# A change to a kernel

A Trainium2 kernel in raw Bass. Each change is traced through the code before it is run; then its result is given, and at the end why.

## The inputs

From the reference program:

~~~python
kernel_name = 'mk_conv_preact_d2_conv_nchw64_r2_24f79a'
~~~

The reference program's inputs, by name, type and shape:

~~~text
x: float32 [32, 32, 56, 56]
L0_conv_w: float32 [32, 32, 3, 3]
L0_conv_gamma: float32 [32]
L0_conv_beta: float32 [32]
L0_conv_bn_mean: float32 [32]
L0_conv_bn_var: float32 [32]
L1_conv_wp_a: float32 [18, 32, 3, 3]
L1_conv_bp_a: float32 [18]
L1_conv_wc_a: float32 [32, 32, 3, 3]
L1_conv_w1_a: float32 [32, 32, 1, 1]
L1_conv_b1_a: float32 [32]
L1_conv_wp_p: float32 [18, 32, 3, 3]
L1_conv_bp_p: float32 [18]
L1_conv_wc_p: float32 [32, 32, 3, 3]
L1_conv_w1_p: float32 [32, 32, 1, 1]
L1_conv_b1_p: float32 [32]
L1_conv_w0: float32 [32, 32, 5, 5]
L1_conv_b0: float32 [32]
~~~

## The kernel

This version passes the check below. Parts that the changes do not touch are left out, as marked.

~~~python
import numpy as np
import concourse.bass as bass
from concourse import mybir
from contextlib import ExitStack
F32 = mybir.dt.float32
BF16 = mybir.dt.bfloat16
U32 = mybir.dt.uint32
ALU = mybir.AluOpType
ACT = mybir.ActivationFunctionType
AX = mybir.AxisListType
B, C, H, W = 32, 32, 56, 56
KW = W // 2 + 1
IMG = H * W
TAPS = 9
NB = 2
QB = 4
NQ = B // QB
PB = 2
PH = PB * H
ZP = 60
SPX = H * KW
DENSE = {2: (0, 7, 14, 21, 29), 3: (0, 7)}
DC = {n: cuts[-1] for n, cuts in DENSE.items()}
BATCHES = [(n, cuts[i], cuts[i + 1]) for n, cuts in DENSE.items() for i in range(len(cuts) - 1)]
NBAT = NB * len(BATCHES)
SUNITS = NBAT * TAPS
NMAX = max(w1 - w0 for _, w0, w1 in BATCHES) * H
DPX = {2: 0, 3: DC[2] * H}
DPXS = DPX[3] + DC[3] * H
HY = 15
HC = 16 * C
GPX, QPX = {}, 0
# ... lines 33 to 36 left out
TABLES = sorted(GPX)
NT = NB * len(TABLES)
T = -(-QPX // 128)
NK = NB * T
BUFS = 7
SETS = 7
assert NK % BUFS == 0 and T % SETS == 0
OFF = 2 * TAPS
PT = OFF + C
PTP = 64
ROW = KW * C
TX, TY = H + 1, KW + 1
CELLS = TX * TY
CELL = 4 * C
CG = 4
NG = C // CG
RB = 7
RFILLS = H // RB
RPX = RB * W
CFILLS = RFILLS // 2
EPS_GN = 1e-5
EPS_SPEC = 1e-8
LEVELS = 15.0
MAGIC = float(2 ** 23)
PI = float(np.pi)
TWO_PI_HI = 6.28125
TWO_PI_LO = float(2 * np.pi - 6.28125)
PI_BELOW = 3.1415925
KWG = -(-KW // 4)
O_COLS = [0, 7, 14, 22, KW]
OFILLS = len(O_COLS) - 1
WCOLS = W + 1
W_CUTS = [round(i * WCOLS / 16) for i in range(17)]
FAR = -2.0 ** 100
Z = [(7, 0, 9)] * KWG
FO, FT = [(34, 0, 40)] * OFILLS, [(12, 0, 16)] * OFILLS
RECIP = [(0, 15, 16)] * 4
PIECES = {
    ("l0", 0): [(0, 3, 60), (0, 26, 26), (0, 20, 20), (0, 2, 14), (0, 8, 8), (0, 20, 20), (0, 20, 20), (0, 34, 36)]
    + [(17, 6, 24)] * RFILLS + [(0, 6, 8)],
    ("l0", 1): [(0, 26, 26), (0, 20, 20), (0, 2, 14), (0, 8, 8), (0, 20, 20), (0, 0, 80)],
    ("fft", 0): [(0, 3, 70)] + [(15, 0, 17)] * 8 + [(17, 0, 20)] * 4 + [(0, 0, 20), (0, 0, 20)],
    ("fft", 1): [(0, 23, 24), (0, 11, 12)] + RECIP + [(0, 11, 12), (0, 11, 12), (0, 11, 24), (0, 6, 8)] + RECIP
    + [(0, 11, 12)] * 6 + [(0, 11, 12), (0, 6, 8), (0, 11, 14)],
    ("fft", 2): Z + FO + FT + [(0, 0, 10)],
    ("fft", 3): Z + FO + FT + [(0, 0, 10)],
    ("dense", 2): Z + FO + FT + [(8, 0, 10)] * PB + [(0, 16, 18)],
    ("dense", 3): Z + FO + FT + [(8, 0, 10)] * PB + [(0, 16, 18)],
    ("fields", 0): [(0, 10, 12), (0, 10, 20), (0, 16, 18), (0, 0, 18), (0, 16, 18)],
    ("load", 0): [(0, 0, 1)],
    ("index0", 0): [(0, 1, 60), (0, 8, 10), (0, 6, 8), (0, 11, 12), (0, 11, 12), (0, 8, 10), (0, 17, 18),
                    (0, 18, 20), (0, 18, 20), (0, 16, 18)],
    ("back", 0): [(0, 2, 100), (0, 11, 12), (0, 11, 12), (0, 21, 22), (0, 21, 22), (0, 11, 14), (0, 0, 60),
                  (0, 11, 12), (0, 21, 22), (0, 21, 22), (0, 13, 14), (0, 11, 12), (0, 11, 12), (0, 4, 6)],
    ("back", 1): [(20, 0, 23)] * (NG // 2) + [(20, 0, 23)] * (NG // 2) + [(12, 0, 14)] * 16,
    ("back", 2): [(66, 0, 70)] * CFILLS,
    ("back", 3): [(0, 17, 20), (0, 17, 20), (0, 0, 60)],
}
PIECES[("index1", 0)] = PIECES[("index0", 0)]
FIRST = [("index1", 0, 0)]
BACK = [(name, step, -1) for name in ("back0", "back1") for step in range(4)]
FRONT = [("l0", 0, 1), ("l0", 1, 1), ("fft0", 0, 1), ("fft0", 1, 1), ("fft0", 2, 1), ("fft0", 3, 1),
         ("fields", 0, 1), ("fft1", 0, 1), ("fft1", 1, 1), ("fft1", 2, 1), ("index0", 0, 1)]
LAST = [("load", 0, 1), ("fft1", 3, 1)]
PROLOGUE = [("l0", 0), ("l0", 1), ("fft0", 0), ("fft0", 1), ("fft0", 2), ("fft0", 3), ("fields", 0), ("load", 0),
            ("fft1", 0), ("fft1", 1), ("fft1", 2), ("index0", 0), ("fft1", 3)]
EPILOGUE = [("back0", 0), ("back0", 1), ("back0", 2), ("back0", 3),
            ("back1", 0), ("back1", 1), ("back1", 2), ("back1", 3)]
UNIT, SLOT, SUM = (44, 29), (0, 31), (50, 4)
KEEP = 66
def pieces(name, step):
    if name[:3] == "fft":
        return PIECES[("dense" if name == "fft0" and step >= 2 else "fft", step)]
    return PIECES[(name[:4] if name[:4] == "back" else name, step)]
def order(has_back, has_front):
    steps = FIRST + (BACK if has_back else []) + (FRONT if has_front else [])
    last = LAST if has_front else []
    pe, ve = SUNITS * UNIT[0] + NK // SETS * SUM[0], SUNITS * UNIT[1] + NK * SLOT[1] + NK // SETS * SUM[1]
    for n, s, _ in steps + last:
        pe, ve = pe + sum(p[0] for p in pieces(n, s)), ve + sum(p[1] for p in pieces(n, s))
    out, at = [], {"pe": 0, "ve": 0, "unit": 0, "slot": 0, "sum": 0, "put": 0}
    def add(kind, n, cost):
        out.append((kind, n))
        at["pe"], at["ve"] = at["pe"] + cost[0], at["ve"] + cost[1]
    def unit():
        add("unit", at["unit"], UNIT)
        at["unit"] += 1
        if at["slot"] >= (at["sum"] + 1) * SETS:
            add("sum", at["sum"], (SUM[0], 0))
            at["sum"] += 1
    def slot():
        full = at["slot"] >= (at["sum"] + 1) * SETS
        if full:
            add("sum", at["sum"], (SUM[0], 0))
            at["sum"] += 1
        add("slot", at["slot"], SLOT)
        at["slot"] += 1
        if at["put"] < at["sum"]:
            add("put", at["put"], (0, SUM[1]))
            at["put"] += 1
    def fill(share):
        while at["pe"] + at["ve"] < share * (pe + ve) and at["unit"] + at["slot"] < SUNITS + NK:
            if at["unit"] == SUNITS or at["slot"] < pace * at["pe"] / pe:
                slot()
            else:
                unit()
    whole = sum(p[2] for n, s, _ in steps for p in pieces(n, s))
    rest = sum(p[2] for n, s, _ in last for p in pieces(n, s))
    pe_last = sum(p[0] for n, s, _ in last for p in pieces(n, s))
    pace = KEEP * pe / (pe - pe_last) if last else NK
    done = 0
    for name, step, ahead in steps + last:
        if name == "load":
            while at["unit"] < SUNITS:
                unit()
        for i, p in enumerate(pieces(name, step)):
            out.append(("piece", (name, step, ahead, i)))
            at["pe"], at["ve"] = at["pe"] + p[0], at["ve"] + p[1]
            done += p[2]
            if at["slot"] < NK:
                fill(done / (whole + rest))
    while at["slot"] < NK or at["unit"] < SUNITS:
        slot() if at["slot"] < NK else unit()
    if at["sum"] < NK // SETS:
        add("sum", at["sum"], SUM)
    add("put", at["put"], SUM)
    out.append(("store", 0))
    return out
GROUPS, LEAD = 3, 3
def pe_events(has_back, has_front):
    work, fill, events, slots = 0, 0, [], []
    for kind, n in order(has_back, has_front):
        if kind == "unit":
            events.append((work + UNIT[0] // 3, "unit", unit_uses(n) + 1))
            events.append((work + UNIT[0], "unit", unit_uses(n) + 2))
            work += UNIT[0]
        elif kind == "sum":
            work += SUM[0]
        elif kind == "slot":
            slots.append(work)
        elif kind == "piece":
            cost = pieces(n[0], n[1])[n[3]][0]
            if cost:
                work += cost
                events.append((work, "fill", fill))
                fill += 1
    assert fill == quad_fills(has_back, has_front)
    return events, slots, work
def gather_pace(has_back, has_front):
    events, slots, _ = pe_events(has_back, has_front)
    pace = []
    for k in range(LEAD, NK):
        lo, hi = slots[k - LEAD], slots[k - LEAD + 1]
        row = []
        for g in range(GROUPS):
            seen = [e for e in events if e[0] <= lo + g * (hi - lo) / GROUPS]
            row.append(seen[-1][1:] if seen else None)
        pace.append(row)
    return [[None] * GROUPS] * LEAD + pace
OFF_FILLS = KWG + 2 * OFILLS
FILLS = {("l0", 0): RFILLS, ("fft0", 0): 8 + 4, ("fft0", 2): OFF_FILLS + PB, ("fft0", 3): OFF_FILLS + PB,
         ("fft1", 0): 8 + 4, ("fft1", 2): OFF_FILLS, ("fft1", 3): OFF_FILLS}
for _n in ("back0", "back1"):
    FILLS |= {(_n, 1): NG // 2 + NG // 2 + 16, (_n, 2): CFILLS}
def closes(s):
    return ([s // TAPS - 1] if s and s % TAPS == 0 else []) + ([NBAT - 1] if s == SUNITS - 1 else [])
def unit_fills(s):
    return 4 + 2 * len(closes(s))
QUAD_USES = sum(unit_fills(s) for s in range(SUNITS)) // 2
def unit_uses(s):
    return sum(unit_fills(i) for i in range(s)) // 2
def fills(name, step):
    return FILLS.get((name, step), 0)
def quad_fills(has_back, has_front):
    steps = FIRST + (BACK if has_back else []) + (FRONT + LAST if has_front else [])
    return sum(fills(n, s) for n, s, _ in steps)
PROLOGUE_FILLS = sum(fills(n, s) for n, s in PROLOGUE)
PAIRS = (1, 0)
OFF_DMAS = [sum(n in GPX for n in range(p * PB, (p + 1) * PB)) + 1 for p in PAIRS]
TABLE_DMAS = [4 * sum(n in GPX for n in range(p * PB, (p + 1) * PB)) for p in PAIRS]
LOADS = 1 + 4 * NB * PB
DVE_L0, DVE_FFT, DVE_IDX, DVE_BACK = 21, 13, 11, 10
ACT_BACK = 2
def build(nc, a):
    x_rows = a["x"].rearrange("b c h w -> (b c) (h w)")
    out_rows = a["out"].rearrange("b c h w -> (b c) (h w)")
    x1_d = nc.dram_tensor("x1_d", (B * C, IMG), F32, kind="Internal").ap()
    xg_d = nc.dram_tensor("xg_d", (B, C, H, W), F32, kind="Internal").ap()
    table_d = nc.dram_tensor("table_d", (2 * NT * CELLS, CELL), F32, kind="Internal").ap()
    off_d = nc.dram_tensor("off_d", (NB, 128 * T, OFF), F32, kind="Internal").ap()
    point_d = nc.dram_tensor("point_d", (NB, B * H, ROW), F32, kind="Internal").ap()
    def_d = nc.dram_tensor("def_d", (NB, 128 * T * C), F32, kind="Internal").ap()
    samp_d = nc.dram_tensor("samp_d", (2, NB, PB, H, KW * C), F32, kind="Internal").ap()
    table_v = table_d.rearrange("(s x y) k -> s x y k", s=2 * NT, x=TX)
    ctx = ExitStack()
    with ctx:
        def sb(name, shape, dt=F32):
            return ctx.enter_context(nc.sbuf_tensor(name, shape, dt))
        def sem(name):
            return ctx.enter_context(nc.semaphore(name))
# ... lines 237 to 271 left out
        gath = sb("gath", [128, BUFS, TAPS * CELL])
        idx_all = sb("idx_all", [128, NK, TAPS], U32)
        wgt = sb("wgt", [128, NK, TAPS, 4])
        xt = sb("xt", [128, SETS, TAPS * C])
        deform = sb("deform", [128, NK, C])
        US = 18100
        u = sb("u", [128, US])
        u_late = u[:, 9200:12000]
        def areas():
            at = [0]
            def take(parts, n):
                at[0] += n
                assert at[0] <= US, at[0]
                return u[0:parts, at[0] - n:at[0]]
            return take
# ... lines 287 to 305 left out
        s_z = take(128, KW * PB * ZP).rearrange("p (w b h) -> p w b h", w=KW, b=PB)
        assert KW * PB * ZP <= 4 * ROW
        s_zr = s_z.rearrange("p w b h -> p (w b) h")
        s_t = take(2 * PTP, OFILLS * 4 * PH).rearrange("p (i n) -> p i n", i=OFILLS)
# ... lines 310 to 319 left out
        k_z = u[:, 0:PB * 60 * WCOLS].rearrange("p (b h w) -> p b h w", b=PB, h=60)
        assert PB * 60 * WCOLS <= 5 * 2 * ROW
        k_o = u[0:PB * C, 5 * 2 * ROW:5 * 2 * ROW + IMG]
        k_ri = take(PH, 2 * ROW).rearrange("p (r g n) -> p r g n", r=2, g=NG)
# ... lines 324 to 327 left out
        ring = [ctx.enter_context(nc.psum_tensor(f"ring{i}", [128, 512], F32)) for i in range(2)]
        pair = [ctx.enter_context(nc.psum_tensor(f"pair{i}", [128, 512], F32)) for i in range(2)]
        ps_x, ps_y, ps_acc = (ctx.enter_context(nc.psum_tensor(n, [128, 512], F32))
                              for n in ("ps_x", "ps_y", "ps_acc"))
        ps_def = ctx.enter_context(nc.psum_tensor("ps_def", [128, 512], F32))
# ... lines 333 to 400 left out
        weighted = sem("weighted")
# ... lines 402 to 404 left out
        def_out = sem("def_out")
        def wait(eng, s, n):
            if not (isinstance(n, int) and n <= 0):
                eng.wait_ge(s, n)
        def chained(eng, s, per, inst):
            n = [0]
            def link(ins=None):
                if ins is None:
                    assert n[0] == per, (s, n[0], per)
                    return
                n[0] += 1
                ins.then_inc(s, 1)
                eng.wait_ge(s, inst * per + n[0])
            return link
        def stage_no(q, name):
            order = ("back0", "back1", "l0", "fft0", "fft1")
            if name not in order:
                return None
            n = order.index(name)
            if isinstance(q, int) and q <= 0:
                return 3 * (q + 1) + n - 2
            if isinstance(q, int) and q == NQ:
                return 5 * NQ - 2 + n
            return q * 5 + 1 + n
        def full(eng, b0, n):
            wait(eng, ring_full[n % 2], b0 + n // 2 + 1)
            return ring[n % 2]
        def free(eng, b0, n):
            wait(eng, ring_free[n % 2], b0 + n // 2)
            return ring[n % 2]
        def pair_filled(eng, b0, n):
            eng.wait_ge(pair_full[n % 2], b0 + n // 2 + 1)
            return pair[n % 2]
        def pair_freed(eng, b0, n):
            wait(eng, pair_free[n % 2], b0 + n // 2)
            return pair[n % 2]
        FX, FK = 0, 8
        FZ, FO, FT, FD = 0, KWG, KWG + OFILLS, KWG + 2 * OFILLS
        BY, BA, BZ, BO = 0, NG // 2, NG, 0
        def walk(q, has_back, has_front, stage, unit, slot, products, put, store):
            done = PROLOGUE_FILLS
            if not (isinstance(q, int) and q == 0):
                done = done + quad_fills(False, True) + (q - 1) * quad_fills(True, True)
            at = None
            for kind, n in order(has_back, has_front):
                if kind == "piece":
                    name, step, ahead, i = n
                    if i == 0:
                        at = stage(name, q + ahead, step, stage_no(q, name), done // 2)
                        done = done + fills(name, step)
                    next(at, None)
                elif kind == "unit":
                    unit(q, n)
                elif kind == "slot":
                    slot(q, n)
                elif kind == "sum":
                    products(q, n)
                elif kind == "put":
                    put(q, n)
                else:
                    store(q)
        def nothing(q, n=0):
            pass
        def program(eng, stage, unit=nothing, slot=nothing, products=nothing, put=nothing, store=nothing):
            done = 0
            for name, step in PROLOGUE:
                for _ in stage(name, 0, step, stage_no(-1, name), done // 2):
                    pass
                done += fills(name, step)
            walk(0, False, True, stage, unit, slot, products, put, store)
            with eng.Fori(1, NQ - 1) as q:
                walk(q, True, True, stage, unit, slot, products, put, store)
            walk(NQ - 1, True, False, stage, unit, slot, products, put, store)
            done += quad_fills(False, True) + (NQ - 2) * quad_fills(True, True)
            done += quad_fills(True, False)
            for name, step in EPILOGUE:
                for _ in stage(name, NQ - 1, step, stage_no(NQ, name), done // 2):
                    pass
                done += fills(name, step)
        block = ctx.enter_context(nc.Block())
        @block.gpsimd
        def _(pool):
            pool.wait_ge(zeroed, NT * 16)
            def quad(q, has_back, has_front):
                pace = gather_pace(has_back, has_front)
                done = PROLOGUE_FILLS
                if has_back:
                    done = done + quad_fills(False, True) + (q - 1) * quad_fills(True, True)
                last = None
                for k in range(NK):
                    if k % T == 0:
                        pool.wait_ge(index_done, q * NB + k // T + 1)
                        pool.sem_inc(turn[0], 1)
                    pool.wait_ge(xt_ready, q * NK + (BUFS - LEAD if k < LEAD else 0) + k + 1)
                    pool.sem_inc(turn[0], 1)
                    for n in range(TAPS):
                        point = pace[k][n // (TAPS // GROUPS)]
                        if n % (TAPS // GROUPS) == 0 and point and point != last:
                            last = point
                            if point[0] == "unit":
                                pool.wait_ge(pair_full[0], q * QUAD_USES + point[1])
                            else:
                                pool.wait_ge(ring_full[point[1] % 2], done // 2 + point[1] // 2 + 1)
                            pool.sem_inc(turn[0], 1)
                        pool.indirect_dma_start(
                            gath[:, k % BUFS, n * CELL:(n + 1) * CELL], None, table_d[:, :],
                            bass.IndirectOffsetOnAxis(idx_all[:, k, n:n + 1], 0)).then_inc(gathered[k % BUFS], 16)
            quad(0, False, True)
            with pool.Fori(1, NQ - 1) as q:
                quad(q, True, True)
            quad(NQ - 1, True, False)
        @block.sync
        def _(sp):
# ... lines 518 to 523 left out
            for tile, name in loads:
                sl = tuple(slice(None) for _ in tile.shape)
                sp.dma_start(tile[sl], a[name]).then_inc(consts_in, 16)
            sp.dma_start(raw_w, a["w_l0"]).then_inc(consts_in, 16)
# ... lines 528 to 535 left out
            for i in range(half):
                sp.dma_start(table_v[half + i], zt).then_inc(zeroed, 16)
            assert 128 * T == QPX
            sp.wait_ge(setup_out, 32)
            def stage(name, f, step, no, b0):
                if name == "l0":
                    if step == 0:
                        if not (isinstance(f, int) and f == 0):
                            sp.dma_start(l_x, x_rows[bass.ds(f * 128, 128), :]).then_inc(x_in, 16)
                        return
# ... lines 546 to 554 left out
                    sp.sem_inc(stage_open, 1)
                elif name[:3] == "fft":
                    th = int(name[3])
                    pr = PAIRS[th]
                    first = f * QB + pr * PB
                    if step == 0:
                        for b in range(PB):
                            sp.dma_start(s_x[b * H:(b + 1) * H].rearrange("p (c w) -> p c w", c=C),
                                         xg_d[bass.ds(first + b, 1)].rearrange("b c h w -> h (b c) w"))\
                                .then_inc(xg_in, 16)
                    elif step == 1:
                        for _ in range(16):
                            yield
                        for br in range(NB):
# ... lines 569 to 573 left out
                            for b in range(PB):
# ... lines 575 to 577 left out
                                for half in range(2):
                                    for par in range(2):
# ... lines 580 to 583 left out
                                        sp.dma_start(dst.rearrange("s x y k -> (s x) y k"),
                                                     src.rearrange("p (j k) -> p j k", j=TY // 2))\
                                            .then_inc(table_out[br], 16)
                    else:
                        br = step - 2
                        last = FT + OFILLS - 1
                        for _ in range(OFF_FILLS):
                            yield
                        sp.wait_ge(ring_free[last % 2], b0 + last // 2 + 1)
                        sp.sem_inc(turn[2], 1)
                        def store_off(px, part, w0):
                            n = H * (KW - w0)
                            sp.dma_start(off_d[br, px:px + n, :].rearrange("(p w) o -> p w o", w=KW - w0),
                                         s_off[br][part:part + H, w0:, :]).then_inc(off_out[br], 16)
# ... lines 598 to 603 left out
                        if step == 3:
# ... lines 605 to 607 left out
                            for i in range(NB):
                                sp.wait_ge(table_out[i], f * (16 * sum(TABLE_DMAS)) + 16 * sum(TABLE_DMAS[:th + 1]))
                                sp.sem_inc(turn[2], 1)
                                sp.wait_ge(off_out[i], f * (16 * sum(OFF_DMAS)) + 16 * sum(OFF_DMAS[:th + 1]))
                                sp.sem_inc(turn[2], 1)
                            if pr == 1:
                                for b in range(PB):
                                    sp.wait_ge(ring_free[(FD + b) % 2], b0 + (FD + b) // 2 + 1)
                            sp.sem_inc(stage_open, 1)
                elif name == "load":
                    sp.wait_ge(tab_ready, f * NB + NB)
                    sp.sem_inc(turn[2], 1)
# ... lines 620 to 636 left out
                    sp.sem_inc(turn[2], 1)
                elif name[:5] == "index":
                    br = int(name[5])
                    i = f * 2 + br
                    sp.wait_ge(table_out[br], f * (16 * sum(TABLE_DMAS)) + 16 * sum(TABLE_DMAS))
                    sp.sem_inc(turn[2], 1)
                    sp.wait_ge(off_out[br], f * (16 * sum(OFF_DMAS)) + 16 * sum(OFF_DMAS))
                    sp.sem_inc(turn[2], 1)
                    wait(sp, index_done, i)
                    sp.sem_inc(turn[2], 1)
                    sp.dma_start(n_pos, off_d[br].rearrange("(p t) o -> p t o", t=T)).then_inc(off_in, 16)
                elif name[:4] == "back":
                    pr = int(name[4])
                    m = f * 2 + pr
                    rows = f * 128 + pr * PB * C
                    if step == 0:
# ... lines 653 to 671 left out
                        sp.dma_start(k_x, x1_d[bass.ds(rows, PB * C), :]).then_inc(x1_in, 16)
                    elif step == 3:
                        yield
                        sp.wait_ge(sum_ready, m * 2 + 2)
# ... lines 676 to 678 left out
                        sp.sem_inc(stage_open, 1)
            def unit(f, s):
                for i in closes(s):
                    br, (n, w0, w1) = i // len(BATCHES), BATCHES[i % len(BATCHES)]
                    sp.wait_ge(samp_ready, f * NBAT + i + 1)
                    sp.sem_inc(turn[2], 1)
                    sp.dma_start(samp_d[bass.ds(f % 2, 1), br, n - PB, :, w0 * C:w1 * C]
                                 .rearrange("a h n -> (a h) n"), samp_s[:, i % 2, 0:(w1 - w0) * C])\
                        .then_inc(samp_out[i % 2], 16)
            def store(f):
                sp.wait_ge(def_ready, f * (NK // SETS) + NK // SETS)
                sp.sem_inc(turn[2], 1)
                for br in range(NB):
                    sp.dma_start(def_d[br].rearrange("(p n) -> p n", p=128),
                                 deform[:, br * T:(br + 1) * T, :].rearrange("p t c -> p (t c)"))\
                        .then_inc(def_out, 16)
            program(sp, stage, unit=unit, store=store)
        @block.tensor
        def _(pe):
            pe.wait_ge(consts_in, 16 * 20)
            pe.wait_ge(setup_dve, 1)
            nc.tensor.matmul(ps_def[:, 0:1], ones[:, :], small[:, 0:1], start=True, stop=True)\
                .then_inc(setup_sum, 1)
            def stage(name, f, step, no, b0):
                if step == 0 and no is not None:
                    wait(pe, stage_open, no)
                if name == "l0":
# ... lines 706 to 710 left out
                    for r in range(RFILLS):
# ... lines 712 to 718 left out
                        yield
                elif name[:3] == "fft":
                    th = int(name[3])
                    m = f * 2 + th
# ... lines 723 to 846 left out
            def part(s):
                n, w0, w1 = BATCHES[s // TAPS % len(BATCHES)]
                return s // (len(BATCHES) * TAPS), n - PB, DPX[n] + w0 * H, (w1 - w0) * H
            def place(f, s, axis):
# ... lines 851 to 854 left out
                if axis == 0:
                    wait(pe, clamp_ready, f * SUNITS + s)
                    nc.tensor.matmul(ps_x[:, 0:size], x_sel[:, at * 128:(at + 1) * 128],
                                     field[:, lo:lo + size], start=True, stop=True).then_inc(px_full, 1)
                else:
                    wait(pe, relu_ready, f * (4 * SUNITS) + 4 * s)
                    nc.tensor.matmul(ps_y[:, 0:size], y_sel[:, at:at + 1].broadcast_to([128, 128]),
                                     field[:, lo:lo + size], start=True, stop=True).then_inc(py_full, 1)
            def weighted_sum(f, s):
                br, b, lo, size = part(s)
                base = f * QUAD_USES + unit_uses(s)
                tap = s % TAPS
                if tap == 0:
                    wait(pe, acc_copied, f * NBAT + s // TAPS)
                pe.wait_ge(pair_free[0], base + 2)
                pe.wait_ge(pair_free[1], base + 2)
                for j in range(4):
                    ins = nc.tensor.matmul(ps_acc[j * C:(j + 1) * C, 0:size], w_samp[:, br, tap, :],
                                           prod[:, s % 2, j, 0:size], start=(tap == 0), stop=(tap == TAPS - 1))
                ins.then_inc(folded, 1)
            def put_out(f, i, base, n):
                nb, w0, w1 = BATCHES[i % len(BATCHES)]
                pe.wait_ge(acc_copied, f * NBAT + i + 1)
                for r in range(2):
                    bank = pair_freed(pe, base, n + r)
                    cols = range(4 * r, min(4 * r + 4, w1 - w0))
                    for w in cols:
                        ins = nc.tensor.matmul(bank[0:H, (w - 4 * r) * C:(w - 4 * r + 1) * C],
                                               samp_t[:, w * H:(w + 1) * H], fold[:, :], start=True, stop=True)
                    ins.then_inc(pair_full[(n + r) % 2], 1)
            def unit(f, s):
                br, b, lo, size = part(s)
                base = f * QUAD_USES + unit_uses(s)
                if s == 0:
                    place(f, s, 0)
                    place(f, s, 1)
                pe.wait_ge(clamp_ready, f * SUNITS + (s + 1))
                for j in range(4):
                    if j == 2 and s:
                        weighted_sum(f, s - 1)
                    bank = pair_freed(pe, base, j)
                    nc.tensor.matmul(bank[:, 0:size], tab[:, b * NB + br, j * 128:(j + 1) * 128],
                                     clamp_x[:, s % 2, 0:size], start=True, stop=True)\
                        .then_inc(pair_full[j % 2], 1)
                    if j < 2 and s + 1 < SUNITS:
                        place(f, s + 1, j)
                if s == SUNITS - 1:
                    weighted_sum(f, s)
                for n, i in enumerate(closes(s)):
                    put_out(f, i, base, 4 + 2 * n)
                if s == SUNITS - 1:
                    pe.sem_inc(units_done, 1)
            def products(f, n):
                k0 = n * SETS
                pe.wait_ge(xt_ready, f * NK + (BUFS + k0 + SETS))
                wait(pe, def_ready, f * (NK // SETS) + n)
                pe.sem_inc(turn[3], 1)
                for tap in range(TAPS):
                    for r in range(4):
                        rows = slice(r * C, (r + 1) * C)
                        ins = nc.tensor.matmul(ps_def[rows, 0:SETS * 32], w_samp[rows, k0 // T, tap, :],
                                               xt[rows, :, tap * 32:(tap + 1) * 32],
                                               start=(tap == 0), stop=(tap == TAPS - 1),
                                               tile_position=(r * C, r * C))
                ins.then_inc(def_full, 1)
            program(pe, stage, unit=unit, products=products)
        @block.scalar
        def _(act):
# ... lines 923 to 929 left out
            nc.scalar.activation(small[:, 3:4], small[:, 2:3], ACT.Sqrt).then_inc(setup_act, 1)
            def stage(name, f, step, no, b0):
                if step == 0 and no is not None:
                    wait(act, stage_open, no)
# ... lines 934 to 1106 left out
            def part(s):
                n, w0, w1 = BATCHES[s // TAPS % len(BATCHES)]
                return (w1 - w0) * H
            def relus(f, s):
                size = part(s)
                act.wait_ge(py_full, f * SUNITS + s + 1)
                wait(act, folded, f * SUNITS + (s - 1))
                for j in range(4):
                    nc.scalar.activation(prod[:, s % 2, j, 0:size], ps_y[:, 0:size], ACT.Relu,
                                         bias=y_bias[:, j:j + 1]).then_inc(relu_ready, 1)
            def copy_out(f, i):
                act.wait_ge(folded, f * SUNITS + (i + 1) * TAPS)
                size = part(i * TAPS)
                cp(samp_t[:, 0:size], ps_acc[:, 0:size]).then_inc(acc_copied, 1)
            def put_out(f, i, base, n):
                nb, w0, w1 = BATCHES[i % len(BATCHES)]
                wait(act, samp_out[i % 2], f * (NBAT // 2 * 16) + i // 2 * 16)
                for r in range(2):
                    bank = pair_filled(act, base, n + r)
                    size = min(4, w1 - w0 - 4 * r) * C
                    ins = cp(samp_s[:, i % 2, 4 * r * C:4 * r * C + size], bank[0:H, 0:size])
                    ins.then_inc(pair_free[(n + r) % 2], 1)
                act.wait_ge(pair_free[0], base + n // 2 + 1)
                act.wait_ge(pair_free[1], base + n // 2 + 1)
                act.sem_inc(samp_ready, 1)
            def unit(f, s):
                base = f * QUAD_USES + unit_uses(s)
                if s == 0:
                    relus(f, s)
                if s + 1 < SUNITS:
                    relus(f, s + 1)
                for n, i in enumerate(closes(s)):
                    copy_out(f, i)
                    put_out(f, i, base, 4 + 2 * n)
            program(act, stage, unit=unit)
        @block.vector
        def _(dve):
# ... lines 1144 to 1149 left out
            v.tensor_reduce(small[:, 0:1], abs_w, AX.X, ALU.add)
            v.tensor_scalar(small[:, 2:3], bnp[:, 3:4], 1e-5, None, ALU.add).then_inc(setup_dve, 1)
            dve.wait_ge(setup_act, 2)
            n = [1]
            def step1(ins):
                n[0] += 1
                ins.then_inc(setup_dve, 1)
                dve.wait_ge(setup_dve, n[0])
# ... lines 1158 to 1167 left out
            def variance(link):
                dve.sem_inc(turn[1], 1)
                link(v.bn_aggr(small[:, 10:12], stats[:, :, :].rearrange("p a b -> p (a b)")))
                link(v.tensor_scalar(small[:, 5:6], small[:, 11:12], EPS_GN, None, ALU.add))
                dve.sem_inc(var_ready, 1)
            def rstd(link, n_th, f):
                dve.wait_ge(std_ready, f * 2 + n_th + 1)
                link(v.reciprocal(small[:, 8:9], small[:, 6:7]))
                link(v.tensor_scalar(small[:, 7:8], small[:, 8:9], small[:, 8:9], small[:, 5:6], ALU.mult, ALU.mult))
                link(v.tensor_scalar(small[:, 7:8], small[:, 7:8], -0.5, 1.5, ALU.mult, ALU.add))
                link(v.tensor_tensor(small[:, 8:9], small[:, 8:9], small[:, 7:8], ALU.mult))
            def stage(name, f, step, no, b0):
                if step == 0 and no is not None:
                    wait(dve, stage_open, no)
                if name == "l0":
                    if step == 0:
# ... lines 1184 to 1216 left out
                        return
                    link = stage.link
                    for i in range(7):
                        if i == 4:
# ... lines 1221 to 1231 left out
                    dve.sem_inc(xg_ready, 1)
                elif name[:3] == "fft":
                    th = int(name[3])
                    m = f * 2 + th
                    if step == 0:
                        stage.link = chained(dve, chain_fft, DVE_FFT, m)
                        for br in range(NB):
                            v.memset(s_map[br][:, 0:2 * C], 0.0)
                            v.memset(s_map[br][:, 31 * C:], 0.0)
                    elif step == 1:
                        quarters = [slice(i * ROW // 4, (i + 1) * ROW // 4) for i in range(4)]
                        link = stage.link
                        dve.wait_ge(polar_ready, m + 1)
                        v.tensor_tensor(s_ss, s_ss, s_sq, ALU.add).then_inc(ss_ready, 1)
# ... lines 1246 to 1259 left out
                        dve.wait_ge(root_ready, m + 1)
                        link(v.tensor_scalar(s_tm, s_rt, 1e-18, None, ALU.max))
                        for cols in quarters:
                            yield
# ... lines 1264 to 1283 left out
                        yield
                        link(v.tensor_scalar(s_mx, s_mx, 2.0, None, ALU.mult))
                        yield
                        link(v.tensor_tensor(s_map[1][:, 2 * C:(2 + KW) * C], s_at, s_mx, ALU.mult))
                        link()
                        dve.sem_inc(map_ready[1], 1)
                    elif PAIRS[th] == 1:
                        br = step - 2
                        for _ in range(OFF_FILLS + PB):
# ... lines 1293 to 1299 left out
                        ins.then_inc(tab_ready, 1)
                elif name == "fields":
                    dve.wait_ge(place_ready, f + 1)
                    wait(dve, dense_in, f * (16 * LOADS))
# ... lines 1304 to 1306 left out
                    dve.wait_ge(chain_field, f * 3 + 1)
                    v.tensor_scalar(pieces_s[:, 3, :], place_a, float(HY), None, ALU.is_ge).then_inc(chain_field, 1)
                    yield
                    dve.wait_ge(cast_ready, f * 2 + 1)
# ... lines 1311 to 1316 left out
                elif name[:5] == "index":
# ... lines 1318 to 1324 left out
                    X, Y = slice(0, TAPS), slice(TAPS, OFF)
# ... lines 1326 to 1333 left out
                    yield
                    v.tensor_scalar(n_fl[:, :, X], n_fl[:, :, X], float(TX - 1), None, ALU.min)
                    link(v.tensor_scalar(n_fl[:, :, Y], n_fl[:, :, Y], float(TY - 1), None, ALU.min))
                    yield
                    link(v.tensor_tensor(n_w1, n_pos, n_fl, ALU.subtract))
# ... lines 1339 to 1346 left out
                    link(v.tensor_tensor(n_id, n_id, cell0[:, :].unsqueeze(2).broadcast_to([128, T, TAPS]), ALU.add))
                    link(v.tensor_scalar(idx_all[:, br * T:(br + 1) * T, :], n_id, float(br * len(TABLES) * CELLS), None,
                                         ALU.add))
                    link()
                    dve.sem_inc(index_done, 1)
                elif name[:4] == "back":
                    pr = int(name[4])
                    m = f * 2 + pr
                    if step == 0:
# ... lines 1356 to 1361 left out
                        yield
                        link(v.tensor_scalar(k_k, k_k, 1.5 * MAGIC, None, ALU.subtract))
                        yield
                        link(v.scalar_tensor_tensor(k_ph, k_k, -TWO_PI_HI, k_ph, ALU.mult, ALU.add))
# ... lines 1366 to 1377 left out
                        yield
                        v.tensor_scalar(k_cs[:, 0:ROW], k_cs[:, 0:ROW], 3 * EPS_SPEC, None, ALU.add)
                        link(v.tensor_scalar(k_sn[:, 0:ROW], k_sn[:, 0:ROW], 2 * EPS_SPEC, None, ALU.add))
                        for r, t in enumerate((k_cs, k_sn)):
                            yield
# ... lines 1383 to 1398 left out
            def part(s):
                n, w0, w1 = BATCHES[s // TAPS % len(BATCHES)]
                return (w1 - w0) * H
            def clamps(f, s):
                size = part(s)
                dve.wait_ge(px_full, f * SUNITS + s + 1)
                v.tensor_scalar(clamp_x[:, s % 2, 0:size], ps_x[:, 0:size], 0.0, 1.0, ALU.max, ALU.min)\
                    .then_inc(clamp_ready, 1)
            woven = []
            def step():
                if woven and next(woven[0], True):
                    woven.pop()
            def finish(q=0, n=0):
                while woven:
                    step()
            def unit(f, s):
                base = f * QUAD_USES + unit_uses(s)
                size = part(s)
                if s == 0:
                    clamps(f, s)
                for j in range(4):
                    dve.wait_ge(relu_ready, f * (4 * SUNITS) + (4 * s + j + 1))
                    bank = pair_filled(dve, base, j)
                    rows = prod[:, s % 2, j, 0:size]
                    v.scalar_tensor_tensor(rows, rows, 1.0, bank[:, 0:size], ALU.min, ALU.mult)\
                        .then_inc(pair_free[j % 2], 1)
                    if j == 1 and s + 1 < SUNITS:
                        clamps(f, s + 1)
                    step()
                finish()
            def slot(q, here):
                finish()
                woven.append(slot_steps(q, here))
            def slot_steps(q, here):
                k = q * NK + here
                buf = here % BUFS
                dve.wait_ge(gathered[buf], q * (NK // BUFS * 16 * TAPS) + (here // BUFS + 1) * (16 * TAPS))
                weights = wgt[:, here, :, :].rearrange("p n k -> p (n k)")
                rows = gath[:, buf, :].rearrange("p (n c) -> p n c", c=C)
                v.tensor_tensor(rows, rows, weights.unsqueeze(2).broadcast_to([128, 4 * TAPS, C]), ALU.mult)\
                    .then_inc(weighted, 1)
                yield
                corner = gath[:, buf, :].rearrange("p (n k c) -> p n (k c)", n=TAPS, c=C)
                low, high = corner[:, :, 0:2 * C], corner[:, :, 2 * C:]
                dve.wait_ge(weighted, 3 * k + 1)
                v.tensor_tensor(low, low, high, ALU.add).then_inc(weighted, 1)
                yield
                dve.wait_ge(weighted, 3 * k + 2)
                v.tensor_tensor(high[:, :, 0:C], low[:, :, 0:C], low[:, :, C:], ALU.add).then_inc(weighted, 1)
                yield
                dve.wait_ge(weighted, 3 * k + 3)
                if here % SETS == 0:
                    wait(dve, def_full, q * (NK // SETS) + here // SETS)
                    dve.sem_inc(turn[1], 1)
                v.transpose(xt[:, here % SETS, :].rearrange("p (n c) -> p n c", c=C), high[:, :, 0:C])\
                    .then_inc(xt_ready, 1)
            def put(q, n):
                finish()
                if n == 0:
                    wait(dve, def_out, q * 32)
                    dve.sem_inc(turn[1], 1)
                dve.wait_ge(def_full, q * (NK // SETS) + n + 1)
                v.transpose(deform[:, n * SETS:(n + 1) * SETS, :].rearrange("p k c -> p (k c)"),
                            ps_def[:, 0:SETS * 32]).then_inc(def_ready, 1)
            program(dve, stage, unit=unit, slot=slot, products=finish, put=put)
def constants():
    def trig(n, m):
        k = np.outer(np.arange(n), np.arange(m)) % H
        c, s = np.cos(2 * np.pi * k / H), np.sin(2 * np.pi * k / H)
        c[(k == 14) | (k == 42)] = 0.0
        s[(k == 0) | (k == 28)] = 0.0
        return c, s
    out = {}
    c, s = trig(H, H)
    f1 = np.zeros((PB, H, PB, 2 * H))
    for b in range(PB):
        f1[b, :, b, :] = np.concatenate([c, -s], 1)
    out["f1"] = f1.reshape(PH, PB, 2 * H)
    cw, sw = trig(W, KW)
    f2 = np.zeros((2, W, 2, 2, KW, 2))
    for j in range(2):
        f2[j, :, 0, 0, :, j], f2[j, :, 0, 1, :, j] = cw, -sw
        f2[j, :, 1, 0, :, j], f2[j, :, 1, 1, :, j] = sw, cw
    out["f2"] = f2.reshape(2 * W, 2, 4 * KW)
    i1 = np.zeros((PB, H, 2, 2, PB, H))
    for b in range(PB):
        i1[b, :, 0, 0, b, :], i1[b, :, 0, 1, b, :] = c / H, s / H
        i1[b, :, 1, 0, b, :], i1[b, :, 1, 1, b, :] = -s / H, c / H
    out["i1"] = i1.reshape(PH, 2, 2 * PH)
    times = np.full((KW, 1), 2.0)
    times[0] = times[-1] = 1.0
    i2 = np.zeros((KW, CG, 2, W, CG))
    for j in range(CG):
        i2[:, j, 0, :, j], i2[:, j, 1, :, j] = times * cw.T / W, -times * sw.T / W
    out["i2"] = i2.reshape(KW * CG, 2, W * CG)
    out["ident"] = np.eye(128)
    px = np.arange(128 * T)
    inside = px < QPX
# ... lines 1497 to 1517 left out
    out["x_sel"] = np.concatenate([x_sel.reshape(128, -1), y_sel.reshape(128, -1)], 1)
    step = (np.arange(128) // C)[:, None] + 4 * np.arange(4)[None, :]
    out["y_bias"] = np.where(step == 0, 1.0, 1.0 - step)
    limit = np.zeros((4, 32))
    limit[:, 0:TAPS], limit[:, TAPS:OFF] = TX, TY
    out["limit"] = limit.reshape(128, 1)
    out["fold"] = np.tile(np.eye(C), (4, 1))
# ... lines 1525 to 1530 left out
    rows, cols = np.tile(np.arange(H), PB), np.arange(KW)
# ... lines 1532 to 1538 left out
def layouts(inputs):
# ... lines 1540 to 1546 left out
    out["bnp"] = np.stack([np.tile(f["L0_conv_" + n], QB) for n in ("gamma", "beta", "bn_mean", "bn_var")], 1)
# ... lines 1548 to 1572 left out
    out["b5"] = np.tile(f["L1_conv_b0"], 2 * PB).reshape(2 * PB * C, 1)
    return {k: np.ascontiguousarray(v) for k, v in out.items()}
def kernel(**inputs):
    import concourse.bacc as bacc
    from concourse.bass_utils import run_bass_kernel_spmd
    nc = bacc.Bacc("TRN2", target_bir_lowering=False, num_devices=1)
    arrays = {**layouts(inputs), **constants()}
    aps = {n: nc.dram_tensor("in_" + n, v.shape, mybir.dt.from_np(v.dtype), kind="ExternalInput").ap()
           for n, v in arrays.items()}
    aps["out"] = nc.dram_tensor("out_0", (B, C, H, W), F32, kind="ExternalOutput").ap()
    build(nc, aps)
    r = run_bass_kernel_spmd(nc, [{"in_" + n: v for n, v in arrays.items()}], core_ids=[0])
    return r.results[0]["out_0"]
~~~

## The check

Each version is built for the chip and then run in the instruction-level simulator with its race detector on. The run must end, and the outputs must be finite and agree with the reference within bounds. A version can fail by a data race, a semaphore race, a deadlock, NaN or inf, wrong values, a read of memory that it has not written, or a refusal by the build. The simulator fills memory that was never written with NaN and refuses most reads of bytes that still belong to an earlier tile.

## Change 1, to the kernel above

~~~diff
--- before.py
+++ after.py
@@ -103,7 +103,7 @@
 EPILOGUE = [("back0", 0), ("back0", 1), ("back0", 2), ("back0", 3),
             ("back1", 0), ("back1", 1), ("back1", 2), ("back1", 3)]
 UNIT, SLOT, SUM = (44, 29), (0, 31), (50, 4)
-KEEP = 66
+CARRY = 3
 def pieces(name, step):
     if name[:3] == "fft":
         return PIECES[("dense" if name == "fft0" and step >= 2 else "fft", step)]
@@ -115,6 +115,7 @@
     for n, s, _ in steps + last:
         pe, ve = pe + sum(p[0] for p in pieces(n, s)), ve + sum(p[1] for p in pieces(n, s))
     out, at = [], {"pe": 0, "ve": 0, "unit": 0, "slot": 0, "sum": 0, "put": 0}
+    slots = NK - CARRY if has_front else NK
     def add(kind, n, cost):
         out.append((kind, n))
         at["pe"], at["ve"] = at["pe"] + cost[0], at["ve"] + cost[1]
@@ -135,15 +136,20 @@
             add("put", at["put"], (0, SUM[1]))
             at["put"] += 1
     def fill(share):
-        while at["pe"] + at["ve"] < share * (pe + ve) and at["unit"] + at["slot"] < SUNITS + NK:
-            if at["unit"] == SUNITS or at["slot"] < pace * at["pe"] / pe:
+        while at["pe"] + at["ve"] < ahead_by + share * (pe + ve - ahead_by) and at["unit"] + at["slot"] < SUNITS + slots:
+            if at["unit"] == SUNITS or at["slot"] < slots * at["pe"] / pe:
                 slot()
             else:
                 unit()
-    whole = sum(p[2] for n, s, _ in steps for p in pieces(n, s))
-    rest = sum(p[2] for n, s, _ in last for p in pieces(n, s))
-    pe_last = sum(p[0] for n, s, _ in last for p in pieces(n, s))
-    pace = KEEP * pe / (pe - pe_last) if last else NK
+    if has_back:
+        for k in range(-CARRY, 0):
+            unit()
+            unit()
+            out.append(("slot", k))
+        unit()
+        out += [("sum", -1), ("put", -1), ("store", -1)]
+    ahead_by = at["pe"] + at["ve"]
+    whole = sum(p[2] for n, s, _ in steps + last for p in pieces(n, s))
     done = 0
     for name, step, ahead in steps + last:
         if name == "load":
@@ -153,14 +159,18 @@
             out.append(("piece", (name, step, ahead, i)))
             at["pe"], at["ve"] = at["pe"] + p[0], at["ve"] + p[1]
             done += p[2]
-            if at["slot"] < NK:
-                fill(done / (whole + rest))
-    while at["slot"] < NK or at["unit"] < SUNITS:
-        slot() if at["slot"] < NK else unit()
-    if at["sum"] < NK // SETS:
-        add("sum", at["sum"], SUM)
-    add("put", at["put"], SUM)
-    out.append(("store", 0))
+            fill(done / whole)
+    while at["slot"] < slots or at["unit"] < SUNITS:
+        slot() if at["slot"] < slots else unit()
+    if has_front:
+        assert at["sum"] == NK // SETS - 1
+        if at["put"] < at["sum"]:
+            add("put", at["put"], SUM)
+    else:
+        if at["sum"] < NK // SETS:
+            add("sum", at["sum"], SUM)
+        add("put", at["put"], SUM)
+        out.append(("store", 0))
     return out
 GROUPS, LEAD = 3, 3
 def pe_events(has_back, has_front):
@@ -172,7 +182,7 @@
             work += UNIT[0]
         elif kind == "sum":
             work += SUM[0]
-        elif kind == "slot":
+        elif kind == "slot" and n >= 0:
             slots.append(work)
         elif kind == "piece":
             cost = pieces(n[0], n[1])[n[3]][0]
@@ -183,7 +193,9 @@
     assert fill == quad_fills(has_back, has_front)
     return events, slots, work
 def gather_pace(has_back, has_front):
-    events, slots, _ = pe_events(has_back, has_front)
+    events, slots, work = pe_events(has_back, has_front)
+    assert CARRY <= LEAD
+    slots.append(work)
     pace = []
     for k in range(LEAD, NK):
         lo, hi = slots[k - LEAD], slots[k - LEAD + 1]
@@ -441,7 +453,7 @@
         FX, FK = 0, 8
         FZ, FO, FT, FD = 0, KWG, KWG + OFILLS, KWG + 2 * OFILLS
         BY, BA, BZ, BO = 0, NG // 2, NG, 0
-        def walk(q, has_back, has_front, stage, unit, slot, products, put, store):
+        def walk(q, old, has_back, has_front, stage, unit, slot, products, put, store):
             done = PROLOGUE_FILLS
             if not (isinstance(q, int) and q == 0):
                 done = done + quad_fills(False, True) + (q - 1) * quad_fills(True, True)
@@ -456,13 +468,13 @@
                 elif kind == "unit":
                     unit(q, n)
                 elif kind == "slot":
-                    slot(q, n)
+                    slot(q, n) if n >= 0 else slot(old, NK + n)
                 elif kind == "sum":
-                    products(q, n)
+                    products(q, n) if n >= 0 else products(old, NK // SETS - 1)
                 elif kind == "put":
-                    put(q, n)
+                    put(q, n) if n >= 0 else put(old, NK // SETS - 1)
                 else:
-                    store(q)
+                    store(q if n >= 0 else old)
         def nothing(q, n=0):
             pass
         def program(eng, stage, unit=nothing, slot=nothing, products=nothing, put=nothing, store=nothing):
@@ -471,10 +483,10 @@
                 for _ in stage(name, 0, step, stage_no(-1, name), done // 2):
                     pass
                 done += fills(name, step)
-            walk(0, False, True, stage, unit, slot, products, put, store)
-            with eng.Fori(1, NQ - 1) as q:
-                walk(q, True, True, stage, unit, slot, products, put, store)
-            walk(NQ - 1, True, False, stage, unit, slot, products, put, store)
+            walk(0, None, False, True, stage, unit, slot, products, put, store)
+            with eng.Fori(0, NQ - 2) as old:
+                walk(old + 1, old, True, True, stage, unit, slot, products, put, store)
+            walk(NQ - 1, NQ - 2, True, False, stage, unit, slot, products, put, store)
             done += quad_fills(False, True) + (NQ - 2) * quad_fills(True, True)
             done += quad_fills(True, False)
             for name, step in EPILOGUE:
~~~

### Trace

1. The hunks, in order.
 - `KEEP = 66` goes and `CARRY = 3` comes.
 - `order`: `slots = NK - CARRY` where `has_front`.
 - `fill`: new share formula, and the slot rate becomes `slots * at["pe"] / pe`.
 - `order`: with `has_back`, a head of units 0..6, slots -3..-1, sum -1, put -1 and store -1 comes before all pieces.
 - `order` tail: with `has_front`, no last sum, put or store.
 - `pe_events`: only slots with `n >= 0` are recorded. `gather_pace`: `slots.append(work)`.
 - `walk`: a parameter `old`, and negative numbers map to `old`.
 - `program`: `Fori(0, NQ - 2) as old`, with `q = old + 1`.
 - Touched: `gath`, `wgt`, `idx_all`, `xt`, `ps_def`, `deform`, `def_d`, and semaphores `gathered`, `weighted`, `xt_ready`, `def_full`, `def_ready`, `def_out`, `pair_full`, `ring_full`. No tensor or semaphore is added.

2. Numbers. The sparse pixels of a quad are 4·29·56 = 6496 less the dense 36·56 = 2016, so 4480 = 35·128. T = 35, NK = 70, NK // SETS = 10, NBAT = 10, SUNITS = 90, NQ = 8. The line defining `QPX` is left out, but `assert 128 * T == QPX` agrees. The carried slots are 67, 68, 69, in buffers 4, 5, 6 and `xt` sets 4, 5, 6.

3. Does `order` build? `slots` and `ahead_by` are both set before `fill` is first called. In the head, `unit()` tests `0 >= 7`, so it emits no sum. In a front walk slot 63 is preceded by sum 8 (from `unit()` or from `slot()`), and sum 9 would need slot count 70, while the count stops at 67. So `at["sum"] == 9` and the assertion holds. Each `slot()` emits one put when one is owed, and sums arrive at most once per seven slots, so put 8 follows slot 63 at once. The removed names `pace`, `rest` and `pe_last` have no printed use left in `order`.

4. Loop range. Before: q = 1..6. Now old = 0..5 and q = old + 1 = 1..6. The tail is `walk(7, 6, True, False)`, where `slots` = 70 and the final sum 9, put 9 and store 0 are emitted. Walk 0 has no head, so `old=None` is never used. Walk 0 leaves slots 67..69, and the first trip runs them with old = 0. Trip 5 runs those of quad 5; the last walk runs those of quad 6. Every quad gets 70 slots, 10 sums, 10 puts and one store.

5. Do counters still advance in order? Vector-engine slots run k = old·70 + 67, 68, 69, then q·70 + 0. `weighted` waits 3k+1..3k+3 match. `gathered[4]` for slot 67 waits old·1440 + 10·144, where the buffer gets 10 fills of 9·16 per quad, so all the fills it has received so far are needed. The next DMA into buffer 4 is k = 4 of quad q, which waits `xt_ready >= q*70 + 5`. With the initial 7, which the PE wait `BUFS + k0 + SETS` implies, that is q·70 − 2 slots done, so slot 67 is done. Reuse is closed by that wait.

6. Gathers of the next quad's start. For k = 0 the wait is q·70 + 4 + 1, meaning q·70 − 2 slots done, again through slot 67; k = 1 needs slot 68 and k = 2 needs slot 69. These now run in walk q's head, which needs only gathers 67..69 of `old`, issued earlier on the Pool queue. Gather 69 itself waits old·70 + 70, which is slot 62. Nothing here circles.

7. Is the pace table in range and acyclic? A front walk records 67 slots plus `work`, indices 0..67. For k = 69, `lo = slots[66]` and `hi = slots[67] = work`. With g ≤ 2 the event lies before the end of that walk, and the carried slot comes in the next walk, so the awaited PE event precedes it. The last walk has 71 entries, enough. For 3 ≤ k ≤ 66 the event precedes slot k−2. Sum -1 adds its work, and the unit and fill numbers in events keep their old meaning.

8. Head trip on all engines, q = 1. Tensor unit 6 emits its products, `place(7,0)`, `place(7,1)` and `weighted_sum(5)`. `place(7,1)` waits `relu_ready` 28 past base: ScalarE has run `relus(6)` in its unit 5. ScalarE's `relus(7)` waits `folded` 6 past base, given by `weighted_sum(5)` in PE unit 6. Vector unit 6 uses bank fills 0..3 and `clamps(7)`, fed by `place(7,0)`. `closes(0..6)` is empty, so SP does nothing. Then PE `products(0, 9)` waits `xt_ready` 7+63+7 = 77. Vector reaches it in its unit 6, whose four `step()` calls emit all of slot 69, with no wait on those products. Put 9 then waits `def_full` 10, and SP's store waits `def_ready` 10. The chain goes one way.

9. `ps_def` and `xt`. Could quad q's slot 0 overwrite `xt` set 0 while sum 9 of `old` reads it? Its `wait(dve, def_full, q*10 + 0)` demands that sum. Sum 9 waits `def_ready >= old*10 + 9`, so put 8 has read the bank; sum 0 of q waits q·10, so put 9 has too. All readers and writers of the bank stay semaphore-ordered.

10. `deform` and `def_d`. Store(old) reads all 35 columns per branch; put 0 of q waits `def_out` q·32, which is store(old) completed at the full 16 per DMA. On SP the store is issued ahead of `back0` of the same walk; the lines holding its `def_out` wait (653 to 671) are left out, but the store still precedes those stages and has the same count.

11. `wgt` and `idx_all`. Carried slots read `wgt[:, 67..69]`, branch 1. `index1` of q overwrites that half, but is emitted after put -1, and slot 69's wait on `gathered` shows the gathers have read `idx_all`. The Vector queue is FIFO and the later steps of the slot wait `weighted` 3k+1, incremented by the instruction that read `wgt`. Next, `index0` of q+1 rewrites slots 0..34: are those consumed? It stands before only `load` and `fft1` step 3, whose PE cost is 56+136+48 = 240 of over 4000, so the slot count there is around 60. It holds in both walk shapes that have `index0`.

12. Units 0..6 now precede the first piece of `index1`. Do they read `field` and `tab` before the `load` DMAs land? `unit` prints no wait on `dense_in`; the head of `place` (851 to 854) and PE stage bodies are left out, so the guard's position is unseen. SP issues the load in the previous walk, so no deadlock results if the guard is there. Issue order alone would not order these reads, since the Trainium skill's DMA page gives only the completion semaphore as ordering. This stays the open risk.

13. Samples. The first write to `samp_d[q % 2]` is at s = 9, still after the head, and back(q−1) reads the other parity. `pair` fills number by unit only, and `ring` fills by stage only, so moving units leaves both sequences intact.

14. Weighing: slots, sums, puts and the store keep their numbers and waits, and no cycle or unordered access is found in the printed lines. The riskiest new access is carried slot 69 reading `gath` and `wgt` across the walk boundary, closed by its `gathered` wait, by `finish()` before `index1`, and by the `xt_ready` wait of gather 2. The unseen guard on `field` keeps some doubt. The forecast is a pass.

Verdict before the run: it passes the check (chance of passing: 85 in 100).

### Result

The version failed with a data race.

~~~text
RaceCondition: Single-core race (core 0)
READ(gath) without proper synchronization with prior op WRITE(gath) that updates gathered3 to 2752, but this READ only waited on gathered3 >= 2736. The prior op is SDMA packets on SWDGE queue 0 (qPoolDynamic) engines 0,1,2,3,4,5,6,7,8,9,10,11,12,13,14,15 (#1224 on engine 0).
Prior Instruction I-5126 :  PL DMACopy out=[dt.float32@gath_set+3456:[[8064, 128], [1, 128]]] in=[dt.float32@table_d_set:[[128, 20520], [1, 128]], dt.uint32@idx_all_set+594:[[630, 128], [1, 1]], R[Pool_last_index_5124]] queue=qPoolDynamic mode=Copy oob_is_err=True cce_op=AluOpType.bypass single_packet=False ant_dge_precooked=False  update:S[gathered3]+=16
Current Instruction I-27246 : DVE TensorTensor wait:S[gathered3]>=1440 out=[dt.float32@gath_set+3456:[[8064, 128], [1, 1152]]] in=[dt.float32@gath_set+3456:[[8064, 128], [1, 1152]], dt.float32@wgt_set+2376:[[2520, 128], [1, 36], [0, 32]]] op=AluOpType.mult  update:S[weighted]++1
~~~

## Trying a fix

The read is slot 66: `wgt_set+2376` is 66·36, buffer 3. Its own wait, `gathered3` >= 1440, is quad 0's constant; 2736 was already covered by an earlier wait. The write, `idx_all_set+594` = 66·9, raises `gathered3` to 2752 = 1440 + 9·144 + 16, so it is quad 1's gather 66. `slot` only queues the generator in `woven`. Formerly the last sum and put called `finish`; the new `has_front` tail ends walk 0 without either after slot 66. Its steps are therefore emitted by the next head's `unit()`, inside `Fori`, with q = 0 fixed for every trip. The body's own slot 66 likewise leaks into the last walk. A repair must emit slot 66 whole within its walk; `slot` is the one place that weaves.

~~~diff
--- before.py
+++ after.py
@@ -1442,4 +1442,6 @@
                 finish()
                 woven.append(slot_steps(q, here))
+                if here == NK - CARRY - 1:
+                    finish()
             def slot_steps(q, here):
                 k = q * NK + here
~~~

Slot 66 is the last slot of every front walk, so finishing it inside `slot` leaves `woven` empty at each loop boundary and keeps its waits tied to its own q. Gather 66 needs only Tensor events before slot 64, so draining early should close no circle. Carried slots finish before put -1. Left-out guards on `field` and a later race hidden by this one remain possible, yet the first loop trip raised none, so a pass is likely. Chance of passing: 87 in 100.

The patched version passed the check.

The pass confirms that emitting slot 66 whole in its own walk removes the race, though the patched version was not run on a chip. It cures the fault and gives up only slot 66's interleaving, in the last walk too, where no boundary needs it. A `finish()` at the end of each walk would also do. "Gather 66 needs only Tensor events before slot 64" is false: `pool.wait_ge(xt_ready, ...)` also asks q·70 + 67, reached by slot 59.

## Why change 1 failed

The code decides the case: a wait's value is fixed by the q its generator captured, and its instructions stand where the generator is advanced. The `finish()` of the closing sum and put protected the boundary before. A chip could be harmed: the DMA page of the Trainium skill says only the full increment shows that the data landed. The later `weighted` waits are stale too, and its Vector page warns about same-engine reads after writes.

The trace in hindsight. Step 5 went wrong. It checked slots 67, 68 and 69 and wrote "`weighted` waits 3k+1..3k+3 match", taking each slot to be emitted where `order` lists it, with the q of its walk. Slot 66, the last one before the boundary, was never examined. Step 3 already held the clue: "put 8 follows slot 63 at once", so the tail's `if at["put"] < at["sum"]` adds nothing after slot 66. Reading `woven.append(slot_steps(q, here))`, then asking what calls `finish()` after that, would have shown the leak.

Step 4's count of 70 slots per quad holds for instructions executed, but says nothing of the values they wait on. Steps 4 and 6 name only slots 67 to 69 as left for the next head, but slot 66's steps run there too. Step 14's "no cycle or unordered access is found in the printed lines" is false, since slot 66's read of `gath` is unordered. What it says of slot 69 holds, because that slot's generator is made and drained in one head with `old` as its q. The guard left open in step 12 is not what the message reports, and the patched version passed without altering it.

To carry over. When a change removes the last item of an unrolled walk, check whether any lazily emitted generator is still pending at the boundary, above all before a hardware loop, where its captured constants would repeat on each trip.
